# A change to a kernel

A Trainium2 kernel in raw Bass. Each change is traced through the code before it is run; then its result is given, and at the end why.

## The kernel

This version passes the check below. Parts that the changes do not touch are left out, as marked.

~~~python
import numpy as np
import concourse.bass as bass
from concourse import mybir
from concourse.alu_op_type import AluOpType as ALU
from contextlib import ExitStack
F32 = mybir.dt.float32
F32R = mybir.dt.float32r
BF16 = mybir.dt.bfloat16
ACT = mybir.ActivationFunctionType
AX = mybir.AxisListType
P = 128
IMAGES, C, HH, WW = 16, 64, 32, 32
L = HH * WW
HALF = L // 2
PAIRS = IMAGES // 2
# ... lines 16 to 20 left out
PW = WW + 2
# ... lines 22 to 40 left out
NPACK = _at
# ... lines 42 to 44 left out
    def link(self, ins):
        self.k += 1
        ins.then_inc(self.sem, 1)
        self.eng.wait_ge(self.sem, self.base + self.k)
# ... lines 49 to 55 left out
def need(eng, sem, value):
    if not (isinstance(value, int) and value <= 0):
        eng.wait_ge(sem, value)
# ... lines 59 to 62 left out
def build(nc, x, pack, out):
    with ExitStack() as ctx:
        def sb(name, shape, dt=F32):
            return ctx.enter_context(nc.sbuf_tensor(name, shape, dt))
        X = sb("X", [P, PAIRS, L])
        W = sb("W", [P, NPACK])
# ... lines 69 to 75 stand in the diff
        MB = sb("MB", [P, 2, CHUNKS, 2], BF16)
        IB = sb("IB", [P, P], BF16)
        PS = ctx.enter_context(nc.psum_tensor("PS", [P, 8, HALF], F32))
        def mat(name, w=P):
            return W[:, OFF[name]:OFF[name] + w]
        def col(name, n=P):
            return W[0:n, OFF[name]:OFF[name] + 1]
        def bank(n):
            return PS[:, n, :]
        def two(n):
            return PS[:, n:n + 2, :].rearrange("p a b -> p (a b)")
# ... lines 87 to 94 left out
        at = [0]
# ... lines 96 to 113 left out
        SB = small(PAIRS)
        TB = small(PAIRS)
# ... lines 116 to 127 left out
        ONE = small(1)
        XS = RA
        ZS = RB[:, 0:PAIRS * L].rearrange("p (a n) -> p a n", a=PAIRS)
        TMP = RB[:, PAIRS * L:2 * PAIRS * L]
        G = [TMP[:, b * L:(b + 1) * L] for b in range(2)]
        AC = [TMP[:, (2 + b) * L:(3 + b) * L] for b in range(2)]
        def temp(n):
            k = [2 * n, 2 * n + 1]
            return [TMP[:, i * HALF:(i + 1) * HALF] if i < 16 else EX[:, (i - 16) * HALF:(i - 15) * HALF]
# ... lines 137 to 141 left out
        tB = list(zip(temp(5), temp(6)))
        tAB, tBB = [[TMP[:, k * L:(k + 2) * L].rearrange("p (j h m) -> p j h m", j=STATE, h=2)[:, :, h, :]
                     for h in range(2)] for k in (3, 5)]
# ... lines 145 to 155 stand in the diff
            return u[:, 1:HH + 1, 1:WW + 1]
        def stack(b, par, e):
            k = 2 * par + e
            k += 4 * ((b + 2) % 3)
            return R[:, k * L:(k + 1) * L]
        G3 = RA
        SLOTS = 4
        PT = [[RB[:, (2 * n + par) * L:(2 * n + par + 1) * L] for par in range(2)] for n in range(SLOTS)]
        SA = [[t[:, par * L:(par + 1) * L] for par in range(2)]
              for t in (RB[:, 8 * L:10 * L], RB[:, 10 * L:12 * L], EX)]
        V = [v.rearrange("p (c m) -> p c m", c=CHUNKS)
             for v in (RA[:, 4, :], RB[:, 12 * L:13 * L], RB[:, 13 * L:14 * L])]
        GB = [RB[:, 14 * L:15 * L], RA[:, 5, :], RA[:, 6, :]]
# ... lines 169 to 179 stand in the diff
        CG = 16
        D = RB[:, 0:PAIRS * L].rearrange("p (c g) -> p c g", c=C)
        AM = [[RB[:, PAIRS * L + (2 * n + a) * CG * P:PAIRS * L + (2 * n + a + 1) * CG * P]
               .rearrange("p (c m) -> p c m", c=CG) for a in range(2)] for n in range(2)]
        D1 = [EX[:, i * HALF:(i + 1) * HALF] for i in range(2)]
        HAT = [EX[:, i * HALF:(i + 1) * HALF].rearrange("p (c y) -> p c y", c=CG) for i in range(4)]
        HATV = W[:, OFF["e12"]:OFF["e12"] + HALF].rearrange("p (c y) -> p c y", c=CG)
        HATP = W[:, OFF["bc0"]:OFF["bc0"] + HALF].rearrange("p (c y) -> p c y", c=CG)
# ... lines 188 to 199 stand in the diff
            g3_dve g3_act hat_done hat_pool am_zero am_dve am_act tr_mm tr_act tr_dve s1_mm s1_copied s2_mm s2_copied
            bk_mm bk_act bk_dve pw_mm res_done stored""".split()
        s = {n: ctx.enter_context(nc.semaphore(n)) for n in names}
# ... lines 203 to 206 left out
        def transposed_out(copy, n):
            q, xb = divmod(n, 8)
            src = bank(2 + n % 4).rearrange("p (x a c) -> p x a c", x=4, a=2)
            dst = D.rearrange("p c (q a x) -> p q x a c", q=2, a=2)[:, q, 4 * xb:4 * xb + 4]
            for a in range(2):
                last = copy(dst[:, :, a], src[:, :, a])
            return last
        def back_out(copy, n):
            q, xb = divmod(n, 8)
            src = bank(n % 4).rearrange("p (x b y) -> p x b y", x=4, b=4)
            dst = S3[:, 4 * q:4 * q + 4, :].rearrange("p b (y x) -> p x b y", x=WW)[:, 4 * xb:4 * xb + 4]
            return copy(dst, src)
        @block.sync
        def _(sp):
            for p in range(PAIRS):
                sp.dma_start(X[:, p, :], xd[:, p, :]).then_inc(x_in[p], 16)
# ... lines 223 to 233 stand in the diff
                zh, zl = parts_of(q)
                for src, places in ((zh, ((0, 32), (0, 64))), (zl, ((64,), (32,)))):
                    if src is zl:
                        sp.wait_ge(s["lo_done"], 2 * q + 2)
                    for par in range(2):
                        for e in range(2):
                            for r in places[e]:
                                k = 2 * e + par
# ... lines 242 to 249 stand in the diff
            sp.wait_ge(s["stack_in"], 16 * NMOVES * (PAIRS + 1))
            for p in range(PAIRS - 1):
                sp.wait_ge(s["res_done"], 2 * p + 2)
                sp.dma_start(od[:, p, :], X[:, p, :]).then_inc(s["stored"], 16)
            for h in range(2):
                sp.wait_ge(s["res_done"], 2 * PAIRS - 1 + h)
                sp.dma_start(half(od, PAIRS - 1, h), half(X, PAIRS - 1, h)).then_inc(s["stored"], 16)
            sp.wait_ge(s["stored"], 16 * (PAIRS + 1))
        @block.vector
        def _(v):
            ch = Chain(v, s["dve_step"])
            link = ch.link
            def coefs_stat(lo=0, hi=PAIRS):
                for p in range(lo, hi):
                    i = v.bn_aggr(MV[:, p, :], BST[:, p, :, :].rearrange("p h k -> p (h k)"))
                link(i)
                mean, var = MV[:, lo:hi, 0], MV[:, lo:hi, 1]
                link(v.tensor_tensor(SQ[:, lo:hi], mean, mean, ALU.mult))
                v.tensor_tensor(var, var, SQ[:, lo:hi], ALU.add).then_inc(s["stat_ready"], 1)
            def coefs_var(nth, lo=0, hi=PAIRS):
                v.wait_ge(s["group_mm"], nth + 1)
                link(v.tensor_copy(GS[:, lo:hi].rearrange("p a b -> p (a b)"), PS[:, 7, 0:2 * (hi - lo)]))
                link(v.tensor_tensor(SQ[:, lo:hi], GS[:, lo:hi, 0], GS[:, lo:hi, 0], ALU.mult))
                link(v.tensor_tensor(VAR[:, lo:hi], GS[:, lo:hi, 1], SQ[:, lo:hi], ALU.subtract))
                v.tensor_scalar(VAR[:, lo:hi], VAR[:, lo:hi], EPS, None, ALU.add).then_inc(s["var_ready"], 1)
            def coefs_shift(nth, lo=0, hi=PAIRS):
                v.wait_ge(s["pow_done"], nth + 1)
                v.scalar_tensor_tensor(SH[:, lo:hi], GS[:, lo:hi, 0], -1.0, SC[:, lo:hi], ALU.mult, ALU.mult)\
                    .then_inc(s["coef_ready"], 1)
                v.wait_ge(s["coef_ready"], nth + 1)
            def coefs(nth, lo=0, hi=PAIRS):
                coefs_stat(lo, hi)
                coefs_var(nth, lo, hi)
                coefs_shift(nth, lo, hi)
# ... lines 284 to 332 left out
            v.wait_ge(s["exp_a"], 1)
            link(v.tensor_scalar(ANEG, AEXP, -1.0, None, ALU.mult))
            taps(5, 1)
            v.wait_ge(s["wdt_mm"], 1)
            v.tensor_copy(WDT[:, :], PS[:, 6, 0:P]).then_inc(s["setup_done"], 1)
            taps(6, 0)
            taps(7, 1)
            v.wait_ge(s["packed"], 16)
            link(v.tensor_copy(IB[:, :], mat("ident")))
            for par in range(2):
# ... lines 343 to 347 left out
                if par:
                    i.then_inc(s["wout_done"], 1)
# ... lines 350 to 359 left out
            def inputs(p, h):
# ... lines 361 to 364 left out
                v.tensor_tensor(PS[:, 1:3, :], PS[:, 1:3, :], both, ALU.mult).then_inc(s["b_read"], 1)
            def scan(p, h):
# ... lines 367 to 369 left out
                for j in range(STATE):
                    first = 0.0 if h == 0 else tB[0][j][:, HALF - 1:HALF]
                    i = v.tensor_tensor_scan(tB[h][j], tA[h][j], bank(1 + j), first, ALU.mult, ALU.add)
                i.then_inc(s["scan_done"], 1)
            def outputs(p, h):
# ... lines 375 to 377 left out
                v.tensor_tensor(tAB[h], PS[:, 3:5, :], tBB[h], ALU.mult).then_inc(s["c_read"], 1)
# ... lines 379 to 414 left out
            v.wait_ge(s["sums_done"], 2 * PAIRS)
            link(v.tensor_tensor(MV, XSUM[:, :, 0, :], XSUM[:, :, 1, :], ALU.add))
            v.tensor_scalar(MV, MV, 1.0 / L, None, ALU.mult).then_inc(s["stat_ready"], 1)
# ... lines 418 to 428 left out
            v.tensor_reduce(BS, BM, AX.X, ALU.add).then_inc(s["stat_ready"], 1)
            v.wait_ge(s["group_mm"], BN1 + 1)
            link(v.tensor_copy(BT[:, 0:2], PS[:, 7, 0:2]))
            link(v.tensor_tensor(BT[:, 2:3], BT[:, 0:1], BT[:, 0:1], ALU.mult))
            link(v.tensor_tensor(BT[:, 3:4], BT[:, 1:2], BT[:, 2:3], ALU.subtract))
            v.tensor_scalar(BT[:, 3:4], BT[:, 3:4], EPS, None, ALU.add).then_inc(s["var_ready"], 1)
            v.wait_ge(s["pow_done"], BN1 + 1)
            link(v.tensor_tensor(BT[:, 5:6], BT[:, 4:5], col("gamma"), ALU.mult))
            link(v.tensor_tensor(BT[:, 6:7], BT[:, 5:6], BT[:, 0:1], ALU.mult))
            link(v.tensor_tensor(BT[:, 6:7], col("beta"), BT[:, 6:7], ALU.subtract))
# ... lines 439 to 451 stand in the diff
                v.wait_ge(s["conv_mm"], 2 * p + h + 1)
                v.scalar_tensor_tensor(YF[b][:, q], bank(h), 0.0, GF[b][:, q], ALU.max, ALU.add)\
                    .then_inc(s["y1_done"], 1)
            def add1(p, b):
                for h in range(2):
                    v.wait_ge(s["w1_mm"], 2 * p + h + 1)
                    v.scalar_tensor_tensor(half(X, p, h), bank(4 + h), col("b11"), half(X, p, h),
                                           ALU.add, ALU.add).then_inc(s["x1_done"], 1)
                v.wait_ge(s["x1_done"], 2 * p + 2)
# ... lines 461 to 473 stand in the diff
                need(v, s["lo_done"], 2 * q + h - 1)
                v.scalar_tensor_tensor(EF[h], bank(6 + h), OMA, EQ[h], ALU.mult, ALU.add).then_inc(s["zf_done"], 1)
            def biased(q, c):
                v.wait_ge(s["asm_mm"], 2 * q + c + 1)
                ba = mat("ba").unsqueeze(1).to_broadcast([P, CHUNKS // 2, P])
# ... lines 479 to 491 left out
            def maximum(q, n, h):
                par, tile = divmod(n, CHUNKS)
                v.wait_ge(s["s_mm"], 32 * q + 2 * n + h + 1)
                v.tensor_reduce(MX[:, par, tile, h:h + 1], bank(2 + h), AX.X, ALU.max)\
                    .then_inc(s["s_read"], 1)
            def both_parts(q, par):
                v.wait_ge(s["s_read"], 32 * q + 16 * par + 16)
                need(v, s["mrow_mm"], 4 * q - 2 + 2 * par)
                v.tensor_reduce(MXX[:, par, :, 0], MX[:, par], AX.X, ALU.max)
                link(v.tensor_reduce(MB[:, par, :, 0], MX[:, par], AX.X, ALU.max))
                link(v.tensor_reduce(MXX[:, par, :, 1], MB[:, par, :, 0:1], AX.X, ALU.max, negate=True))
                with nc.allow_low_precision(reason="the second part of a maximum in two bf16 parts"):
                    v.tensor_reduce(MB[:, par, :, 1], MXX[:, par], AX.X, ALU.add).then_inc(s["m_ready"], 1)
# ... lines 505 to 508 left out
            def residual(p, h):
                v.tensor_tensor(half(X, p, h), bank(6 + h), half(X, p, h), ALU.add).then_inc(s["x2_done"], 1)
# ... lines 511 to 516 left out
            def attend(p, b, lead=True, lag=True, v0=9, extra={}):
                for n in range(2 * CHUNKS):
                    if n in extra:
                        extra[n]()
                    if lead:
# ... lines 522 to 534 left out
                        if n == 13:
                            both_parts(p + 1, 0)
                    if n in (4, 5):
                        add_first(p, b, n - 4)
                    if lag:
                        if n in (7, 8):
                            scaled(p - 1, n - 7)
                            residual(p - 1, n - 7)
                        if n in (9, 14):
# ... lines 544 to 581 stand in the diff
                                                 15: lambda: coefs_shift(GN2B, 3, PAIRS)})
            with v.Fori(0, 2) as k:
                ch.enter(k, 3 * 6)
                for c in range(3):
                    attend(3 * k + c + 1, (c + 1) % 3)
                ch.leave(2)
            grid = mat("grid", WW).unsqueeze(1).to_broadcast([P, CG, WW])
            def hat(g, a):
                w = HAT[2 * min(g, 1) + a]
                tv = mat(("thy", "thx")[a], C)[:, g * CG:(g + 1) * CG].unsqueeze(2).to_broadcast([P, CG, WW])
# ... lines 592 to 652 left out
            for n in range(16):
# ... lines 654 to 660 left out
                if n in (5, 6, 9, 10):
                    at = 2 * (n % 4 - 1)
# ... lines 663 to 666 left out
            with v.Fori(0, PAIRS // 2) as k:
                for j in range(4):
                    v.wait_ge(s["pw_mm"], 4 * k + j + 1)
                    v.tensor_tensor(half(X, 2 * k + j // 2, j % 2), bank(4 + j),
                                    half(X, 2 * k + j // 2, j % 2), ALU.add).then_inc(s["res_done"], 1)
        @block.scalar
        def _(a):
# ... lines 674 to 676 left out
            a.wait_ge(s["packed_early"], 16)
            act(AEXP, W[:, OFF["al0"]:OFF["al0"] + STATE], ACT.Exp).then_inc(s["exp_a"], 1)
            a.preload_act_table_set("silu_and_others")
            def first(p, b):
                a.wait_ge(s["xz_mm"], 2 * p + 1)
                need(a, s["silux_done"], p - 1)
                act(AC[b], two(2 * b), ACT.Identity, bias=col("cb"), scale=col("cw3")).then_inc(s["tap_done"], 1)
# ... lines 684 to 688 left out
            def soft_parts(p, h):
# ... lines 690 to 692 left out
                act(tE[h], bank(7), ACT.Abs, bias=col("bdt")).then_inc(s["dta_read"], 1)
                need(a, s["da_done"], n - 1)
                need(a, s["dtx_done"], n - 1)
                act(tM[h], bank(7), ACT.Relu, bias=col("bdt")).then_inc(s["dt_read"], 1)
            def soft(p, h):
                n = 2 * p + h
                a.wait_ge(s["dta_read"], n + 1)
                act(tE[h], tE[h], ACT.Exp, scale=-1.0).then_inc(s["e_done"], 1)
# ... lines 701 to 703 left out
                act(bank(0), tE[h], ACT.Identity, bias=ONE).then_inc(s["u_done"], 1)
# ... lines 705 to 716 left out
            a.wait_ge(s["setup_done"], 1)
# ... lines 718 to 734 left out
            def inverse_sd(p, h):
# ... lines 736 to 739 left out
                act(tR[h], tR[h], ACT.Exp, scale=-0.5).then_inc(s["r_done"], 1)
            def sums0(p, h):
# ... lines 742 to 748 left out
                i.then_inc(s["sums_done"], 1)
# ... lines 750 to 773 left out
            with a.Fori(2, PAIRS - 1) as p:
# ... lines 775 to 778 left out
            turn(PAIRS - 1, 0, lead=False)
            turn(PAIRS - 1, 1, lead=False)
            square(PAIRS - 1, 1)
# ... lines 782 to 800 stand in the diff
                act(EQ[h], bank(6 + h), ACT.Identity, bias=AB, scale=col("a12"))
                act(bank(6 + h), bank(6 + h), ACT.Relu, bias=col("b12")).then_inc(s["z_read"], 1)
            def high_z(q, h):
                if h == 0:
                    need(a, s["stack_in"], 16 * NMOVES * q)
                a.wait_ge(s["zf_done"], 2 * q + h + 1)
                act(parts_of(q)[0][:, h * HALF:(h + 1) * HALF], EF[h], ACT.Copy).then_inc(s["hi_done"], 1)
            def probs(p, n):
                j, par = STEPS[n]
                slot = PT[j % SLOTS][par]
# ... lines 811 to 818 left out
                for h in range(2):
                    a.wait_ge(s["t_mm"], 32 * p + 2 * n + h + 1)
                    act(slot[:, h * HALF:(h + 1) * HALF], bank(4 + h), ACT.Exp).then_inc(s["p_ready"], 1)
            def max_rows(q, b, par):
                for h in range(2):
                    a.wait_ge(s["mrow_mm"], 4 * q + 2 * par + h + 1)
                    act(stack(b, par, 0)[96:98, h * HALF:(h + 1) * HALF], PS[96:98, 6 + h, :],
                        ACT.Copy).then_inc(s["m_copied"], 1)
            def product_out(p, h):
# ... lines 828 to 830 left out
                act(OT[h], bank(h), ACT.Copy).then_inc(s["acc_read"], 1)
            def inverse(p, h):
# ... lines 833 to 836 left out
                act(bank(6 + h), bank(6 + h), ACT.Exp, scale=-1.0).then_inc(s["rec_done"], 1)
            def attend(p, b, lead=True, lag=True):
                for n in range(2 * CHUNKS):
                    if n == 15 and lead:
                        max_rows(p + 1, (b + 1) % 3, 0)
                    probs(p, n)
                    if n == 1:
                        max_rows(p, b, 1)
                    if n in (2, 3) and lead:
                        parts(p + 2, n - 2)
                    if n in (2, 3) and lag:
                        product_out(p - 1, n - 2)
                    if n in (4, 5) and lead:
                        high_z(p + 2, n - 4)
# ... lines 851 to 857 stand in the diff
                    high_z(q, h)
            max_rows(0, 0, 0)
            attend(0, 0, lag=False)
            with a.Fori(0, 2) as k:
                for c in range(3):
                    attend(3 * k + c + 1, (c + 1) % 3)
            attend(PAIRS - 1, 1, lead=False)
            def normed3(p):
                act(G3[:, p, :], X[:, p, :], ACT.Identity, scale=SC[:, p:p + 1], bias=SH[:, p:p + 1])\
                    .then_inc(s["g3_act"], 1)
            a.wait_ge(s["coef_ready"], GN3A + 1)
# ... lines 869 to 876 left out
            def place(g, q):
# ... lines 878 to 881 left out
                act(AM[g % 2][0][r, :, 32 * q:32 * q + 32], HAT[2 * min(g, 1)][r], ACT.Relu,
                    bias=ONE[r] if g >= 2 else 0.0).then_inc(s["am_act"], 1)
            a.wait_ge(s["add_done"], 6 * (PAIRS - 1))
            a.wait_ge(s["add_dve"], 6)
            for n in list(range(8)) + list(range(8, 16, 2)):
                if n == 8:
# ... lines 888 to 891 left out
                    a.wait_ge(s["coef_ready"], GN3B + 1)
# ... lines 893 to 907 left out
        def _(g):
            ch = Chain(g, s["pool_step"])
            link = ch.link
            def power(nth, lo=0, hi=PAIRS):
                g.wait_ge(s["var_ready"], nth + 1)
                if nth == BN1:
                    g.tensor_tensor(BT[:, 4:5], BT[:, 3:4], MHALF[:, 0:1], ALU.pow).then_inc(s["pow_done"], 1)
# ... lines 915 to 921 stand in the diff
                    .then_inc(s["g_ready"], 1)
            def add_bias(p):
                g.wait_ge(s["g_ready"], p + 1)
                g.tensor_scalar(X[:, p, :], X[:, p, :], 1.0, col("lnb"), ALU.mult, ALU.add).then_inc(s["xb_done"], 1)
            power(IN_A, 0, 1)
            g.wait_ge(s["coef_ready"], IN_A + 1)
            normal(0)
            power(IN_B, 1, 3)
            g.wait_ge(s["coef_ready"], IN_B + 1)
# ... lines 931 to 935 left out
            g.wait_ge(s["coef_ready"], IN_C + 1)
# ... lines 937 to 943 left out
            g.wait_ge(s["coef_ready"], IN_D + 1)
            normal(6)
            add_bias(5)
# ... lines 947 to 956 stand in the diff
                g.wait_ge(s["dt_read"], n + 1)
                link(g.tensor_tensor(tM[h], tM[h], tU[h], ALU.add))
                g.tensor_tensor(tM[h], tM[h], tE[h], ALU.subtract).then_inc(s["dt_done"], 1)
# ... lines 960 to 976 left out
            with g.Fori(2, PAIRS) as p:
                ch.enter(p - 2, 4)
                soft(p, 0)
                output(p - 1, 1)
                soft(p, 1)
# ... lines 982 to 1000 stand in the diff
                m = min(q, PAIRS - 1)
                g.tensor_scalar(GB[q % 3], X[:, m, :], SC[:, m:m + 1], SH[:, m:m + 1], ALU.mult, ALU.add)\
                    .then_inc(s["gb_ready"], 1)
            def low_z(q):
                for h in range(2):
# ... lines 1006 to 1008 left out
                    cols = slice(h * HALF, (h + 1) * HALF)
                    zh, zl = parts_of(q)
                    g.tensor_tensor(zl[:, cols], EF[h], zh[:, cols], ALU.subtract).then_inc(s["lo_done"], 1)
            def sums(p):
                for j in range(2, CHUNKS):
# ... lines 1014 to 1023 left out
                    if j == 6 and p == 0:
                        g.wait_ge(s["coef_ready"], GN2B + 1)
                        normed(3)
            def clear(k):
                g.memset(RB[:, k * L:(k + 1) * L], 0.0).then_inc(s["am_zero"], 1)
            def minus(b):
                for par in range(2):
                    g.memset(stack(b, par, 1)[96:98, :].bitcast(F32), -1.0).then_inc(s["minus_done"], 1)
# ... lines 1032 to 1045 stand in the diff
                if 0 < p < PAIRS - 2:
                    normed(p + 3)
                if p == PAIRS - 1:
                    power(GN3A, 0, PAIRS - 2)
# ... lines 1050 to 1070 left out
            for gr in (2, 3):
# ... lines 1072 to 1076 left out
                g.tensor_tensor(HAT[2], HAT[2], HATP, ALU.subtract).then_inc(s["hat_pool"], 1)
                g.wait_ge(s["hat_pool"], gr - 1)
        @block.tensor
        def _(t):
            mm = t.matmul
            def group(nth, lo=0, hi=PAIRS):
                t.wait_ge(s["stat_ready"], nth + 1)
                if nth == BN1:
                    i = mm(PS[:, 7, 0:2], mat("batch"), BS)
                else:
                    i = mm(PS[:, 7, 0:2 * (hi - lo)], mat("pairs"), MV[:, lo:hi].rearrange("p a b -> p (a b)"))
                i.then_inc(s["group_mm"], 1)
# ... lines 1089 to 1101 left out
            t.wait_ge(s["packed_early"], 16)
            group(IN_A, 0, 1)
            t.wait_ge(s["coef_ready"], IN_A + 1)
# ... lines 1105 to 1116 left out
            t.wait_ge(s["packed"], 16)
            mm(PS[:, 6, 0:P], W[0:2 * RANK, OFF["dtl"]:OFF["dtl"] + P],
               W[0:2 * RANK, OFF["dtr"]:OFF["dtr"] + P]).then_inc(s["wdt_mm"], 1)
# ... lines 1120 to 1122 left out
            t.wait_ge(s["setup_done"], 1)
            t.wait_ge(s["silux_done"], 1)
            def dt(p, h):
                n = 2 * p + h
                need(t, s["dt_read"], n)
                mm(bank(7), WDT[:, :], half(XS, p, h)).then_inc(s["dt_mm"], 1)
# ... lines 1129 to 1134 left out
            def project_out(p, h):
# ... lines 1136 to 1138 left out
                mm(bank(5), mat("wout"), tY[h]).then_inc(s["o_mm"], 1)
            def variance(p, h):
# ... lines 1141 to 1143 left out
                mm(bank(6), mat("mean64"), tQ[h]).then_inc(s["v_mm"], 1)
# ... lines 1145 to 1160 left out
            turn(0, 0, lag=False)
            t.wait_ge(s["wout_done"], 1)
            turn(0, 1)
            with t.Fori(1, PAIRS - 1) as p:
                turn(p, 0)
                turn(p, 1)
            turn(PAIRS - 1, 0, lead=False)
            turn(PAIRS - 1, 1, lead=False)
            project_out(PAIRS - 1, 1)
            variance(PAIRS - 1, 1)
# ... lines 1171 to 1200 stand in the diff
                    if isinstance(q, int) and q < 2:
                        need(t, s["v_done"], 2 * q)
                    else:
                        t.wait_ge(s["m_copied"], 4 * q - 4)
                mm(bank(6 + h), mat("e12"), GB[b][:, h * HALF:(h + 1) * HALF]).then_inc(s["z_mm"], 1)
            def values(q, b, h):
                if isinstance(q, int) and q < 2:
                    t.wait_ge(s["zf_done"], 4 * q + 1 + h)
                else:
                    t.wait_ge(s["x2_done"], 2 * q - 3 + h)
                for c in range(CHUNKS // 2):
                    at = h * HALF + c * P
                    i = mm(PS[:, 6 + h, c * P:(c + 1) * P], GB[b][:, at:at + P], mat("wa"))
                i.then_inc(s["asm_mm"], 1)
            def rows(q, b, n, h):
                par, tile = divmod(n, CHUNKS)
                if n == 0 and h == 0:
                    t.wait_ge(s["stack_in"], 16 * NMOVES * q + 16 * NMOVES)
                need(t, s["s_read"], 32 * q + 2 * n + h - 1)
                mm(bank(2 + h), stack(b, par, 0)[0:96, tile * P:(tile + 1) * P],
                   stack(b, par, 1)[0:96, h * HALF:(h + 1) * HALF]).then_inc(s["s_mm"], 1)
            def max_rows(q, par):
                if par == 0:
                    t.wait_ge(s["v_done"], 2 * q + 2)
                t.wait_ge(s["m_ready"], 2 * q + par + 1)
                for h in range(2):
                    if par:
                        t.wait_ge(s["m_copied"], 4 * q + h + 1)
                    for c in range(4):
                        i = mm(PS[96:98, 6 + h, c * P:(c + 1) * P], MB[:, par, 4 * h + c, :], IB[:, :])
                    i.then_inc(s["mrow_mm"], 1)
            def scores(p, b, n):
# ... lines 1233 to 1235 left out
                for h in range(2):
                    need(t, s["p_ready"], 32 * p + 2 * n + h - 1)
                    mm(bank(4 + h), stack(b, par, 1)[0:98, j * P:(j + 1) * P],
                       stack(b, par, 0)[0:98, h * HALF:(h + 1) * HALF]).then_inc(s["t_mm"], 1)
# ... lines 1240 to 1250 left out
            def sums(p, b, h):
# ... lines 1252 to 1259 left out
                else:
                    t.wait_ge(s["zf_done"], 2 * p + 7 + h)
# ... lines 1262 to 1267 left out
            def attend(p, b, lead=True, lag=True, first=False):
                for n in range(2 * CHUNKS):
# ... lines 1270 to 1279 left out
                    if n == 2 and not lead:
                        t.wait_ge(s["m_copied"], 4 * PAIRS)
                        group(GN3A, 0, PAIRS - 2)
                    if n in (2, 3) and lead:
                        operands(p + 2, (b + 2) % 3, n - 2)
                    if n in (5, 6) and lag:
                        sums(p - 1, (b + 2) % 3, n - 5)
                    v0 = 7 if first else 9
                    if n in (v0, v0 + 1) and lead:
                        values(p + 1, (b + 1) % 3, n - v0)
                    if n == 12 and first:
                        t.wait_ge(s["v_done"], 4)
# ... lines 1292 to 1320 stand in the diff
            t.wait_ge(s["minus_done"], 5)
            with t.Fori(0, 2) as k:
                for c in range(3):
                    attend(3 * k + c + 1, (c + 1) % 3)
            attend(PAIRS - 1, 1, lead=False)
# ... lines 1326 to 1331 left out
            for n in range(16):
# ... lines 1333 to 1345 left out
                for c in range(4):
                    xx = 4 * xb + c
                    src = G3[:, 4 * q:4 * q + 4, :].rearrange("p b (y x) -> p x (b y)", x=WW)[:, xx]
# ... lines 1349 to 1378 left out
            for n in range(16):
# ... lines 1380 to 1382 left out
                for c in range(4):
                    xx = 4 * xb + c
                    src = E[:, xx, 2 * q:2 * q + 2, :].rearrange("p a c -> p (a c)")
# ... lines 1386 to 1389 left out
            for j in range(4):
                mm(bank(4 + j), mat("wpw"), half(S3, j // 2, j % 2)).then_inc(s["pw_mm"], 1)
            with t.Fori(1, PAIRS // 2) as k:
                for j in range(4):
                    t.wait_ge(s["res_done"], 4 * k + j - 3)
                    mm(bank(4 + j), mat("wpw"), half(S3, 2 * k + j // 2, j % 2)).then_inc(s["pw_mm"], 1)
def _packed(w):
    pack = np.zeros((P, NPACK + 9 * P), np.float32)
# ... lines 1398 to 1401 left out
    def column(name, v, n=2):
        pack[:n * len(v), OFF[name]] = np.tile(v, n)
# ... lines 1404 to 1412 left out
    pack[:, OFF["ba"]:OFF["ba"] + P] = np.tile(w["L2_conv_ba"], 2)[None]
# ... lines 1414 to 1426 left out
    for name, key in (("cb", "L0_conv_conv_b"), ("bdt", "L0_conv_b_dt"), ("dpar", "L0_conv_D_param"),
                      ("lng", "L0_conv_ln_g"), ("lnb", "L0_conv_ln_b"), ("gamma", "L1_conv_gamma"),
                      ("beta", "L1_conv_beta"), ("b11", "L1_conv_b_1x1"), ("wdw", "L3_conv_w_dw")):
# ... lines 1430 to 1432 left out
    pack[:, OFF["b12"]] = np.concatenate([np.tile(w["L2_conv_b%d" % e], 2) for e in (1, 2)])
# ... lines 1434 to 1443 left out
def kernel(**inputs):
# ... lines 1445 to 1449 left out
    args = [nc.dram_tensor(n, a.shape, F32, kind="ExternalInput").ap() for n, a in arrays.items()]
    args.append(nc.dram_tensor("out", arrays["x"].shape, F32, kind="ExternalOutput").ap())
    build(nc, *args)
    return run_bass_kernel_spmd(nc, [arrays], core_ids=[0]).results[0]["out"]
~~~

## The check

Each version is built for the chip and then run in the instruction-level simulator with its race detector on. The run must end, and the outputs must be finite and agree with the reference within bounds. A version can fail by a data race, a semaphore race, a deadlock, NaN or inf, wrong values, a read of memory that it has not written, or a refusal by the build. The simulator fills memory that was never written with NaN and refuses most reads of bytes that still belong to an earlier tile.

## Change 1, to the kernel above

~~~diff
--- before.py
+++ after.py
@@ -69,7 +69,8 @@
         RA = sb("RA", [P, PAIRS, L])
         RB = sb("RB", [P, 2 * PAIRS * L])
         R = sb("R", [P, 12 * L], F32R)
-        WS = sb("WS", [P, 2, 9, P], F32R)
+        WS = sb("WS", [P, 2, L], F32R)
+        WC = sb("WC", [P, 9, C])
         WDT = sb("WDT", [P, P])
         SM = sb("SM", [P, 512])
         EX = sb("EX", [P, 2 * L])
@@ -145,11 +146,9 @@
         tQ = temp(7)
         tR = temp(8)
         tY = temp(9)
-        LBP = TMP[:, 4 * L:4 * L + 9 * P]
-        def padded(n):
-            return R[:, n * PW * PW:(n + 1) * PW * PW].rearrange("p (a c) -> p a c", a=PW)
-        UH, UL = [padded(0), padded(1)], [padded(2), padded(3)]
-        UF = [TMP[:, b * L:(b + 1) * L] for b in range(2)]
+        PLANES = RB[:, 0:4 * PW * PW].rearrange("p (n a c) -> p n a c", n=4, a=PW)
+        UA, UB = [PLANES[:, b] for b in range(2)], [PLANES[:, 2 + b] for b in range(2)]
+        OF_A, OF_B = slice(0, C), slice(C, P)
         GF = [TMP[:, (2 + b) * L:(3 + b) * L] for b in range(2)]
         YF = [TMP[:, (4 + b) * L:(5 + b) * L] for b in range(2)]
         def inner(u):
@@ -169,11 +168,15 @@
         OT = [RA[:, 7, 0:HALF], RA[:, 7, HALF:L]]
         EQ, EF = [[RA[:, i, h * HALF:(h + 1) * HALF] for h in range(2)] for i in (0, 2)]
         ZEARLY = [R[:, i * L:(i + 1) * L] for i in (5, 6)]
-        ZLATE = [WS[:, i, :, :].rearrange("p a b -> p (a b)")[:, 0:L] for i in range(2)]
+        ZLATE = [WS[:, i, :] for i in range(2)]
         def parts_of(q):
             return ZEARLY if isinstance(q, int) and q < 2 else ZLATE
-        PER = 27
-        FILLS = {(6, 0): (4, 19), (6, 1): (9, 0), (7, 0): (9, 0), (7, 1): (10, 0)}
+        SLOTS1 = 9
+        FILLS = {5: (3, 7), 6: (0, 12), 7: (0, 13)}
+        def fills_at(p, slot):
+            first, count = FILLS[p]
+            start = sum(c for q, (_, c) in FILLS.items() if q < p)
+            return [start + j for j in range(count) if first + j * (SLOTS1 - first) // count == slot]
         STEPS = [(0, 0), (1, 0), (0, 1), (1, 1)] + [(j, par) for j in range(2, CHUNKS) for par in range(2)]
         LAST = [2, 3] + list(range(5, 2 * CHUNKS, 2))
         NMOVES = 12
@@ -188,12 +191,12 @@
         E = RA.rearrange("p b n -> p (b n)").rearrange("p (x g c) -> p x g c", g=4, c=C)
         S3 = RB[:, 0:PAIRS * L].rearrange("p (b n) -> p b n", b=PAIRS)
         IN_A, IN_B, IN_C, IN_D, GN1, BN1, GN2A, GN2B, GN3A, GN3B = range(10)
-        names = """packed_early packed lbp_in zero_done exp_a wdt_mm wout_done setup_done dve_step act_step pool_step
+        names = """packed_early packed wc_in edges_done exp_a wdt_mm wout_done setup_done dve_step act_step pool_step
             stat_ready group_mm var_ready pow_done coef_ready
             g_ready xb_done xz_mm tap_done taps_done silux_done siluz_done
             dt_mm b_mm c_mm o_mm v_mm e_done dta_read u_done dt_read nd_done ln_done dt_done dtx_done
             b_read da_done scan_done c_read hc_done y_done sq_done r_done normed0 blk0_done sums_done
-            u_ready g1_ready uh_done ul_done conv_mm y1_done w1_mm x1_done
+            g1_ready ua_done ub_first ub_done shifted_even shifted_odd conv_mm y1_done w1_mm x1_done
             minus_done gb_ready z_mm z_read zf_done hi_done lo_done stack_in asm_mm asm_done v_part v_done
             s_mm s_read m_ready
             mrow_mm m_copied t_mm p_ready pv_done first_added add_done add_dve sum_mm ln_sum rec_done acc_read x2_done
@@ -223,11 +226,27 @@
                 if p == 0:
                     sp.dma_start(W[:, NLATE:NPACK], pack[:, NLATE:NPACK]).then_inc(s["packed_early"], 16)
             sp.dma_start(W[:, 0:NLATE], pack[:, 0:NLATE]).then_inc(s["packed"], 16)
-            sp.dma_start(LBP, pack[:, NPACK:NPACK + 9 * P]).then_inc(s["lbp_in"], 16)
+            taps9 = pack[:, NPACK:NPACK + 9 * P].rearrange("p (t m) -> p t m", t=9)
+            low_a, low_b = taps9[OF_A, :, 0:C], taps9[OF_B, :, C:P]
+            sp.dma_start(WC[OF_A, 0:3], low_a[:, 0:3]).then_inc(s["wc_in"], 16)
+            sp.dma_start(WC[OF_B, 0:3], low_b[:, 3:6]).then_inc(s["wc_in"], 16)
+            sp.dma_start(WC[OF_A, 3:6], low_a[:, 3:6]).then_inc(s["wc_in"], 16)
+            sp.dma_start(WC[OF_B, 3:6], low_b[:, 0:3]).then_inc(s["wc_in"], 16)
+            sp.dma_start(WC[OF_A, 6:9], low_a[:, 6:9]).then_inc(s["wc_in"], 16)
+            sp.dma_start(WC[OF_B, 6:9], low_b[:, 6:9]).then_inc(s["wc_in"], 16)
+            def shifts(p):
+                b = p % 2
+                rows = slice(PW, PW * PW)
+                to = slice(0, (PW - 1) * PW)
+                for u, done, src, dst in ((UA, "ua_done", OF_A, OF_B), (UB, "ub_done", OF_B, OF_A)):
+                    flat = u[b].rearrange("p a c -> p (a c)")
+                    if done == "ub_done" and p == 0:
+                        sp.wait_ge(s["ub_first"], 1)
+                    else:
+                        sp.wait_ge(s[done], p + 1 if done == "ua_done" else p)
+                    sp.dma_start(flat[dst, to], flat[src, rows])                        .then_inc(s["shifted_odd" if b else "shifted_even"], 16)
             def stacked(q, b):
                 need(sp, s["t_mm"], 32 * q - 64)
-                if isinstance(q, int) and q == 1:
-                    sp.wait_ge(s["conv_mm"], 2 * PAIRS)
                 if isinstance(q, int) and q == 2:
                     sp.wait_ge(s["stack_in"], 32 * NMOVES)
                 sp.wait_ge(s["hi_done"], 2 * q + 2)
@@ -242,8 +261,14 @@
                                 sp.dma_start(stack(b, par, e)[r:r + CR, :].bitcast(F32),
                                              src[k * CR:(k + 1) * CR, :].bitcast(F32))\
                                     .then_inc(s["stack_in"], 16)
-            for q in range(3):
-                stacked(q, q)
+            sp.wait_ge(s["edges_done"], 3)
+            for p in range(6):
+                shifts(p)
+            stacked(0, 0)
+            shifts(6)
+            shifts(7)
+            stacked(1, 1)
+            stacked(2, 2)
             with sp.Fori(1, 3) as k:
                 for c in range(3):
                     stacked(3 * k + c, c)
@@ -439,13 +464,6 @@
             link(v.tensor_scalar(SB, SC, BT[:, 5:6], None, ALU.mult))
             v.tensor_scalar(TB, SH, BT[:, 5:6], BT[:, 6:7], ALU.mult, ALU.add).then_inc(s["coef_ready"], 1)
             v.wait_ge(s["coef_ready"], BN1 + 1)
-            def low(p, b):
-                if isinstance(p, int) and p == 0:
-                    v.wait_ge(s["u_ready"], 1)
-                v.wait_ge(s["uh_done"], p + 1)
-                need(v, s["conv_mm"], 2 * p - 2)
-                v.tensor_tensor(inner(UL[b]), UF[b].rearrange("p (y x) -> p y x", y=HH), inner(UH[b]),
-                                ALU.subtract).then_inc(s["ul_done"], 1)
             def relu(p, b, h):
                 v.wait_ge(s["g1_ready"], p + 1)
                 q = slice(h * HALF, (h + 1) * HALF)
@@ -461,13 +479,6 @@
                 for h in range(2):
                     i = stats(p, h)
                 return i
-            def turn1(p, b, lead=True, lag=True):
-                if lead:
-                    low(p + 1, 1 - b)
-                relu(p, b, 0)
-                relu(p, b, 1)
-                if lag:
-                    return add1(p - 1, 1 - b)
             def operands(q, h):
                 v.wait_ge(s["z_read"], 2 * q + h + 1)
                 need(v, s["hi_done"], 2 * q + h - 1)
@@ -544,38 +555,47 @@
                             end_stats(p - 1, n // 14)
                 if lead:
                     both_parts(p + 1, 1)
-            low(0, 0)
-            turn1(0, 0, lag=False)
-            with v.Fori(0, 2) as k:
-                turn1(2 * k + 1, 1)
-                turn1(2 * k + 2, 0)
-            coefs(GN2A, 0, 3)
-            low(6, 0)
-            relu(5, 1, 0)
+            v.wait_ge(s["edges_done"], 3)
+            v.tensor_scalar(inner(UB[0])[OF_B], X[OF_B, 0, :].rearrange("p (y x) -> p y x", y=HH),
+                            SB[OF_B, 0:1], TB[OF_B, 0:1], ALU.mult, ALU.add).then_inc(s["ub_first"], 1)
+            for p in range(4):
+                if p:
+                    i = add1(p - 1, (p - 1) % 2)
+                if p == 3:
+                    link(i)
+                    coefs_stat(0, 3)
+                relu(p, p % 2, 0)
+                if p == 3:
+                    coefs_var(GN2A, 0, 3)
+                relu(p, p % 2, 1)
+            coefs_shift(GN2A, 0, 3)
+            add1(3, 1)
             for h in range(2):
                 operands(0, h)
-            relu(5, 1, 1)
-            add1(4, 0)
-            low(7, 1)
+            relu(4, 0, 0)
+            relu(4, 0, 1)
             for c in range(2):
                 biased(0, c)
                 negative(0, 0, c)
                 positive(0, 0, c)
-            for h in range(2):
-                operands(1, h)
             at = 0
-            for (p, h), (count, _) in FILLS.items():
-                for n in range(at, at + count):
-                    maximum(0, *divmod(n, 2))
-                    if n == 17:
-                        both_parts(0, 0)
-                at += count
-                if h == 1 and p == 7:
-                    both_parts(0, 1)
-                relu(p, p % 2, h)
-                if h == 1 and p == 6:
-                    add1(5, 1)
-            add1(6, 0)
+            for p in (5, 6, 7):
+                for k in range(SLOTS1):
+                    if k == 3:
+                        add1(p - 1, (p - 1) % 2)
+                    if k == 6:
+                        relu(p, p % 2, 0)
+                    if (p, k) == (6, 5):
+                        operands(1, 0)
+                    if (p, k) == (6, 6):
+                        operands(1, 1)
+                    for n in fills_at(p, k):
+                        maximum(0, *divmod(n, 2))
+                        if n == 17:
+                            both_parts(0, 0)
+                        if n == 31:
+                            both_parts(0, 1)
+                relu(p, p % 2, 1)
             link(add1(7, 1))
             attend(0, 0, lag=False, v0=7, extra={8: lambda: coefs_stat(3, PAIRS),
                                                  13: lambda: coefs_var(GN2B, 3, PAIRS),
@@ -782,19 +802,16 @@
             inverse_sd(PAIRS - 1, 1)
             sums0(PAIRS - 1, 0)
             sums0(PAIRS - 1, 1)
-            def high(p, b):
-                a.wait_ge(s["u_ready"], p + 1)
+            def natural(p, u, of, done):
                 need(a, s["conv_mm"], 2 * p - 2)
-                act(inner(UH[b]), UF[b].rearrange("p (y x) -> p y x", y=HH), ACT.Copy)\
-                    .then_inc(s["uh_done"], 1)
-            a.wait_ge(s["zero_done"], 1)
+                act(inner(u[p % 2])[of], X[of, p, :].rearrange("p (y x) -> p y x", y=HH), ACT.Identity,
+                    scale=SB[of, p:p + 1], bias=TB[of, p:p + 1]).then_inc(s[done], 1)
+            a.wait_ge(s["edges_done"], 3)
             a.wait_ge(s["coef_ready"], BN1 + 1)
-            act(inner(UH[0]), X[:, 0, :].rearrange("p (y x) -> p y x", y=HH), ACT.Identity,
-                scale=SB[:, 0:1], bias=TB[:, 0:1]).then_inc(s["uh_done"], 1)
-            high(1, 1)
-            with a.Fori(1, 3) as k:
-                high(2 * k, 0)
-                high(2 * k + 1, 1)
+            natural(0, UA, OF_A, "ua_done")
+            for p in range(1, 6):
+                natural(p, UA, OF_A, "ua_done")
+                natural(p, UB, OF_B, "ub_done")
             def parts(q, h):
                 a.wait_ge(s["z_mm"], 2 * q + h + 1)
                 need(a, s["zf_done"], 2 * q + h - 1)
@@ -851,7 +868,10 @@
                     if n in (5, 6) and lag:
                         inverse(p - 1, n - 5)
             for q in range(2):
-                high(6 + q, q)
+                if q:
+                    for p in (6, 7):
+                        natural(p, UA, OF_A, "ua_done")
+                        natural(p, UB, OF_B, "ub_done")
                 for h in range(2):
                     parts(q, h)
                 for h in range(2):
@@ -915,7 +935,6 @@
                 else:
                     g.tensor_tensor(SC[:, lo:hi], VAR[:, lo:hi], MHALF[:, lo:hi], ALU.pow)\
                         .then_inc(s["pow_done"], 1)
-            g.memset(R[:, 0:4 * PW * PW].bitcast(F32), 0.0).then_inc(s["zero_done"], 1)
             def normal(p):
                 need(g, s["xz_mm"], 2 * p - 2)
                 g.tensor_scalar(G[p % 2], X[:, p, :], SC[:, p:p + 1], SH[:, p:p + 1], ALU.mult, ALU.add)\
@@ -947,10 +966,6 @@
             normal(7)
             add_bias(6)
             add_bias(7)
-            g.wait_ge(s["lbp_in"], 16)
-            link(g.tensor_copy(WS[:, 0, :, :].rearrange("p a b -> p (a b)"), LBP))
-            link(g.tensor_tensor(WS[:, 1, :, :].rearrange("p a b -> p (a b)"), LBP,
-                                 WS[:, 0, :, :].rearrange("p a b -> p (a b)"), ALU.subtract))
             def soft(p, h):
                 n = 2 * p + h
                 g.wait_ge(s["ln_done"], n + 1)
@@ -982,19 +997,17 @@
                 output(p, 0)
                 ch.leave(PAIRS - 2)
             output(PAIRS - 1, 1)
+            g.wait_ge(s["sums_done"], 10)
+            for edge in (PLANES[:, :, 0, :], PLANES[:, :, PW - 1, :], PLANES[:, :, 1:PW - 1, 0:PW:PW - 1]):
+                g.memset(edge, 0.0).then_inc(s["edges_done"], 1)
             power(GN1)
             power(BN1)
             g.wait_ge(s["coef_ready"], BN1 + 1)
-            def u1(p):
-                need(g, s["ul_done"], p - 1)
-                g.tensor_scalar(UF[p % 2], X[:, p, :], SB[:, p:p + 1], TB[:, p:p + 1], ALU.mult, ALU.add)\
-                    .then_inc(s["u_ready"], 1)
             def g1(p):
                 need(g, s["y1_done"], 2 * p - 2)
                 g.tensor_scalar(GF[p % 2], X[:, p, :], SC[:, p:p + 1], SH[:, p:p + 1], ALU.mult, ALU.add)\
                     .then_inc(s["g1_ready"], 1)
-            for p in range(7):
-                u1(p)
+            for p in range(5):
                 g1(p)
             def normed(q):
                 need(g, s["asm_mm"], 2 * q - 4)
@@ -1032,14 +1045,15 @@
                     need(g, s["minus_done"], 2 * b + par)
             power(GN2A, 0, 3)
             g.wait_ge(s["coef_ready"], GN2A + 1)
-            for q in range(3):
-                normed(q)
-            u1(7)
+            normed(0)
+            g1(5)
+            normed(1)
             low_z(0)
+            normed(2)
+            g1(6)
             g1(7)
             low_z(1)
             g.wait_ge(s["lo_done"], 4)
-            g.wait_ge(s["conv_mm"], 2 * PAIRS)
             minus(1)
             g.wait_ge(s["y1_done"], 2 * PAIRS)
             for p in range(PAIRS):
@@ -1171,30 +1185,47 @@
             group(GN1)
             group(BN1)
             t.wait_ge(s["coef_ready"], BN1 + 1)
-            def conv(p, b, h, extra={}):
-                if h == 0:
-                    t.wait_ge(s["uh_done"], p + 1)
-                need(t, s["y1_done"], 2 * p + h - 1)
-                rows = HH // 2
-                for n in range(PER):
-                    w, u = ((0, UH), (1, UH), (0, UL))[n // 9]
-                    if h == 0 and n == 18:
-                        t.wait_ge(s["ul_done"], p + 1)
-                    y, xx = divmod(n % 9, 3)
-                    for step in extra.get(n, ()):
+            BAND = HH // 2
+            def conv_out(of, h):
+                return PS[of, h, :].rearrange("p (y x) -> p y x", y=BAND)
+            def rows01(p, h, dx):
+                b = p % 2
+                y = slice(h * BAND, (h + 1) * BAND)
+                mm(conv_out(OF_A, h), WC[:, dx, :], UA[b][:, y, dx:dx + WW], start=(h == 0 and dx == 0),
+                   stop=(h == 1 and dx == 2))
+                return mm(conv_out(OF_B, h), WC[:, 3 + dx, :], UB[b][:, y, dx:dx + WW],
+                          start=(h == 0 and dx == 0), stop=(h == 1 and dx == 2))
+            def rows2(p, dx):
+                b = p % 2
+                for of, u in ((OF_A, UA), (OF_B, UB)):
+                    for h in range(2):
+                        k = (OF_A, OF_B)[h]
+                        y = h * BAND + 2 - (k is not of)
+                        i = mm(conv_out(of, h), WC[k, 6 + dx, :], u[b][k, y:y + BAND, dx:dx + WW],
+                               start=(h == 1 and dx == 0), stop=(h == 0 and dx == 2))
+                return i
+            def pointwise(p, b, h):
+                t.wait_ge(s["y1_done"], 2 * p + h + 1)
+                need(t, s["x1_done"], 2 * p + h - 1)
+                mm(bank(4 + h), mat("w11"), YF[b][:, h * HALF:(h + 1) * HALF]).then_inc(s["w1_mm"], 1)
+            def turn1(p, extra={}):
+                t.wait_ge(s["shifted_odd" if p % 2 else "shifted_even"], 32 * (p // 2) + 32)
+                for k in range(SLOTS1):
+                    if k == 3 and p:
+                        pointwise(p - 1, (p - 1) % 2, 0)
+                        pointwise(p - 1, (p - 1) % 2, 1)
+                    for step in extra.get(k, ()):
                         step()
-                    i = mm(bank(h).rearrange("p (y x) -> p y x", y=rows), WS[:, w, n % 9, :],
-                           u[b][:, h * rows + y:h * rows + y + rows, xx:xx + WW], start=(n == 0), stop=(n == PER - 1))
-                i.then_inc(s["conv_mm"], 1)
-            def pointwise(p, b, h, ahead=True):
-                t.wait_ge(s["y1_done"], 2 * p + 3 if ahead else 2 * p + h + 1)
-                mm(bank(4 + h), mat("w11"), YF[b][:, h * HALF:(h + 1) * HALF]).then_inc(s["w1_mm"], 1)
-            def turn1(p, b, lag=True, extra=({}, {})):
-                conv(p, b, 0, extra[0])
-                conv(p, b, 1, extra[1])
-                if lag:
-                    pointwise(p - 1, 1 - b, 0)
-                    pointwise(p - 1, 1 - b, 1)
+                    if k < 3:
+                        need(t, s["y1_done"], 2 * p - 1)
+                        rows01(p, 0, k)
+                    elif k < 6:
+                        need(t, s["y1_done"], 2 * p)
+                        i = rows2(p, k - 3)
+                    else:
+                        i = rows01(p, 1, k - 6)
+                    if k in (5, 8):
+                        i.then_inc(s["conv_mm"], 1)
             def operands(q, b, h):
                 if h == 0:
                     t.wait_ge(s["gb_ready"], q + 1)
@@ -1292,29 +1323,21 @@
                         group(GN2B, 3, PAIRS)
                     if n == 14 and lead:
                         max_rows(p + 1, 0)
-            turn1(0, 0, lag=False)
-            with t.Fori(0, 2) as k:
-                turn1(2 * k + 1, 1)
-                turn1(2 * k + 2, 0)
-            turn1(5, 1, extra=({18: [lambda: group(GN2A, 0, 3)]},
-                               {18: [lambda: t.wait_ge(s["coef_ready"], GN2A + 1), lambda: operands(0, 0, 0)],
-                                20: [lambda: operands(0, 0, 1)]}))
-            extras, at = {(6, 0): {2: [lambda: values(0, 0, 0)], 5: [lambda: values(0, 0, 1)],
-                                   16: [lambda: operands(1, 1, 0)], 18: [lambda: operands(1, 1, 1)]}}, 0
-            for key, (count, start) in FILLS.items():
-                for j in range(count):
-                    extras.setdefault(key, {}).setdefault(start + j * (PER - start) // count, [])\
-                        .append(lambda m=at + j: rows(0, 0, *divmod(m, 2)))
-                at += count
-            extras[7, 1].setdefault(22, []).extend([lambda: t.wait_ge(s["zf_done"], 4), lambda: max_rows(0, 0)])
-            turn1(6, 0, extra=(extras[6, 0], extras[6, 1]))
-            conv(7, 1, 0, extras[7, 0])
-            conv(7, 1, 1, extras[7, 1])
-            for p in (6, 7):
-                for h in range(2):
-                    if p == 7:
-                        t.wait_ge(s["x1_done"], 13 + h)
-                    pointwise(p, p % 2, h, p == 6)
+            t.wait_ge(s["wc_in"], 6 * 16)
+            extras = {3: {8: [lambda: group(GN2A, 0, 3)]},
+                      4: {3: [lambda: t.wait_ge(s["coef_ready"], GN2A + 1), lambda: operands(0, 0, 0)],
+                          4: [lambda: operands(0, 0, 1)]},
+                      5: {1: [lambda: values(0, 0, 0)], 2: [lambda: values(0, 0, 1)]},
+                      6: {3: [lambda: operands(1, 1, 0)], 4: [lambda: operands(1, 1, 1)]},
+                      7: {6: [lambda: t.wait_ge(s["zf_done"], 4), lambda: max_rows(0, 0)]}}
+            for p in FILLS:
+                for k in range(SLOTS1):
+                    for m in fills_at(p, k):
+                        extras[p].setdefault(k, []).append(lambda m=m: rows(0, 0, *divmod(m, 2)))
+            for p in range(PAIRS):
+                turn1(p, extras.get(p, {}))
+            for h in range(2):
+                pointwise(7, 1, h)
             t.wait_ge(s["minus_done"], 1)
             t.wait_ge(s["x1_done"], 2 * PAIRS)
             attend(0, 0, lag=False, first=True)
~~~

### Trace

1. The diff, in order.
   - Tiles: `WS` shrinks to [P,2,L]; new `WC` [P,9,C] in F32.
   - `PLANES` on RB[0:4624] gives `UA`/`UB`, replacing `UH`/`UL` in R and `UF`.
   - `ZLATE`, `FILLS`, `fills_at`, and the semaphores wc_in, edges_done, ua_done, ub_first, ub_done, shifted_even/odd.
   - Sync: six `WC` loads, `shifts(p)`, and `stacked` without its conv_mm wait.
   - Vector: `low` removed, `ub_first` added, loop over p rebuilt.
   - Scalar: `natural` replaces `high`.
   - Pool: R memset, LBP split and `u1` removed; edge memsets added; `g1`/`normed`/`low_z` reordered; conv_mm wait before `minus(1)` removed.
   - Tensor: `rows01`, `rows2`, `pointwise`, `turn1`, extras.

2. Space. The known tiles per partition are X 32768, RA 32768, RB 65536, R 49152, WS 8192, WC 2304, WDT 512, SM 2048, EX 8192, MB 64, IB 256: 201792 bytes. W needs 4·NPACK more, and NPACK is in left-out lines. Growth is 8192+2304−9216 = 1280 bytes. About 212,800 bytes are usable, so W may have about 2750 columns. The total cannot be formed; a small risk remains.

3. Convolution mapping. UA holds image A natural in partitions 0–63 and the same shifted up a row in 64–127; UB is the mirror. `WC[OF_A,0:3]` is tap row 0, `WC[OF_B,0:3]` is tap row 1, so `rows01` on UA gives rows 0 and 1. `WC[:,3+dx]` holds tap 1 in A (shifted) and tap 0 in B (natural), right for UB. `rows2`, h=0: k=OF_A; UA natural y=2..17; UB in A is shifted, y=1..16, i.e. natural 2..17. For h=1, k=OF_B: UA shifted y=17..32 is natural 18..33; UB natural 18..33. The shift writes rows 0..32, so row 32 is the last needed. All nine taps agree.

4. Flags. Does each bank open and close its group once? Bank 0 opens in `rows01(p,0,0)` and closes in `rows2` dx=2; bank 1 opens in `rows2` (h==1, dx==0) and closes in `rows01(p,1,2)`. Outputs at partitions 0–63 and 64–127 are different quadrants, and the Trainium skill's PSUM page says zero regions are bank × written quadrants, so neither start clears the other's bits. In `rows2` row tile A writes only bank 0 and row tile B only bank 1, so two half-height row tiles never share a bank. Operands are F32 SBUF, outputs 512 fp32: legal.

5. Who writes PLANES before the first read? Edge memsets cover row 0, row 33, and columns 0 and 33 of rows 1–32, disjoint. `natural` fills interiors for UA p=0.. and UB p≥1; DVE's `ub_first` fills UB p=0. Scalar, vector and sync all wait edges_done 3. Shift source rows 1..33 are therefore written. Do edges trample ZS? 4624 columns reach pair 4; the pool waits `sums_done` ≥ 10, two per pair for pairs 0–4. The bodies reading ZS are left out; no printed line shows a later reader. Interiors come after coef_ready BN1, which follows sums_done 16.

6. Plane reuse. `natural(p)` waits conv_mm ≥ 2p−2, which is all of pair p−2 (increments at k=5 and k=8). Middle trip p=4: conv_mm ≥ 6, pairs 0..2 done. The shift for p waits ua_done p+1, or ub_done p since pair 0 of UB counts on ub_first: p=1 waits ub_done 1. Can a DMA still be reading the source? Pair p−2's turn waited for its shift, so no.

7. Shifted semaphores. Each parity gains 32 per pair; p=0 waits 32, p=2 waits 64, p=7 waits 128. Could pair p+2 feed pair p's wait? Its DMA is issued only after `natural(p+2)`, which waits for pair p's convolution, which waited first. Each wait needs the full total. wc_in at 96 is all six loads.

8. PSUM readers. k<3 waits y1_done 2p−1 (bank 0 of p−1 read), k≥3 waits 2p (bank 1). `pointwise(p)` waits x1_done 2p+h−1, the reader of bank 4+h for p−1. YF[b] for p: `add1(p-2)` precedes `relu(p)` on DVE, having waited w1_mm, so the tensor engine's read is done. GF: `need(y1_done, 2p-2)` covers p−2.

9. Deadlock around pair 3. DVE: add1(2) waits w1_mm 6, given in turn1(3) k=3, which needs y1_done 6: relu(2) is done. coefs_stat; relu(3,0) waits conv_mm 7 (k=5); group at k=8; coefs_var; relu(3,1) conv_mm 8. Pool reaches `power(GN2A)` after g1(4), needing y1_done 6. add1(3) waits w1_mm 8 from turn1(4) k=3, before that slot's coef_ready step. operands(0) at k=3,4 then meet z_read: scalar has passed natural(5), which needs conv_mm 8. Closed. `link(i)` orders coefs_stat behind the last bn_stats.

10. Pair 5: values wait zf_done 1,2; biased waits asm_mm. `rows` m=0 at k=3 waits stack_in 192: sync passes shifts(5), then stacked(0) with hi_done 2 and lo_done 2; Pool reaches low_z(0) after g1(5), needing y1_done 8. fills_at(5) gives slots 3,3,4,5,6,7,8; pair 6 m=7..18; pair 7 m=19..31: 32 in all, each in the same order on both engines. Row m waits s_read m−1; row 14 at (6,5) needs 13, and maximum 12 is in slot 3.

11. Pairs 6 and 7. shifts(6) and (7) sit behind stacked(0) only; natural(6) needs conv_mm 10, natural(7) 12, before parts(1). z_mm 3 comes in turn1(6) k=3, after turn1(5) finished, so natural(7) is not stuck. DVE operands(1,0) at (6,5) needs lo_done 1. g1_ready 7 and 8 come from g1(6), g1(7) with y1_done 10 and 12. max_rows(0,0) at (7,6) needs m_ready 1, from m=17 in (6,7), and zf_done 4 from (6,6). The final pointwise needs y1_done 16 and x1_done 14. No cycle.

12. Removed conv_mm waits. stack(1) is R[0:4L], where UH/UL used to lie; the planes are now in RB, so nothing remains to guard. PT on RB[0:8L] is written after t_mm, behind every convolution on the tensor queue. minus(1) needs minus_done 2 after one memset: the earlier increment that the tensor's waits of 1 and 5 imply is left out and untouched. ZLATE columns are written by high_z and low_z before stacked reads them.

13. X hazards. add1(p) writes X[p] after w1_mm, which follows conv p, hence natural(p), and relu's g1_ready. Both readers are ordered.

14. Forecast. No fault follows from the printed lines. The riskiest access is the shift DMA overwriting a plane half that the tensor engine read two pairs earlier; `need(a, s["conv_mm"], 2 * p - 2)` ahead of `ua_done`/`ub_done` closes it. What remains uncertain is the left-out readers of ZS and the size of W. A pass is expected.

Verdict before the run: it passes the check (chance of passing: 82 in 100).

### Result

The version passed the check. It also gave the right result on a Trainium2 chip.

## Why change 1 passed

A near version failed with a semaphore race:

~~~text
SemaphoreRace: PE (I-4273) waits for semaphore $151 shifted >= 32, which can be met by SP (I-70) (incremented it to 16), SP (I-72) (incremented it to 32) and also by SP (I-74) (incremented it to 48), SP (I-76) (incremented it to 64): on hardware the wait may pass after either.
~~~

From that version to this one:

~~~diff
--- before.py
+++ after.py
@@ -197,5 +197,5 @@
             dt_mm b_mm c_mm o_mm v_mm e_done dta_read u_done dt_read nd_done ln_done dt_done dtx_done
             b_read da_done scan_done c_read hc_done y_done sq_done r_done normed0 blk0_done sums_done
-            g1_ready ua_done ub_first ub_done shifted conv_mm y1_done w1_mm x1_done
+            g1_ready ua_done ub_first ub_done shifted_even shifted_odd conv_mm y1_done w1_mm x1_done
             minus_done gb_ready z_mm z_read zf_done hi_done lo_done stack_in asm_mm asm_done v_part v_done
             s_mm s_read m_ready
@@ -245,5 +245,5 @@
                     else:
                         sp.wait_ge(s[done], p + 1 if done == "ua_done" else p)
-                    sp.dma_start(flat[dst, to], flat[src, rows]).then_inc(s["shifted"], 16)
+                    sp.dma_start(flat[dst, to], flat[src, rows])                        .then_inc(s["shifted_odd" if b else "shifted_even"], 16)
             def stacked(q, b):
                 need(sp, s["t_mm"], 32 * q - 64)
@@ -581,7 +581,7 @@
             at = 0
             for p in (5, 6, 7):
-                first, count = FILLS[p]
-                add1(p - 1, (p - 1) % 2)
                 for k in range(SLOTS1):
+                    if k == 3:
+                        add1(p - 1, (p - 1) % 2)
                     if k == 6:
                         relu(p, p % 2, 0)
@@ -1210,5 +1210,5 @@
                 mm(bank(4 + h), mat("w11"), YF[b][:, h * HALF:(h + 1) * HALF]).then_inc(s["w1_mm"], 1)
             def turn1(p, extra={}):
-                t.wait_ge(s["shifted"], 32 * p + 32)
+                t.wait_ge(s["shifted_odd" if p % 2 else "shifted_even"], 32 * (p // 2) + 32)
                 for k in range(SLOTS1):
                     if k == 3 and p:
~~~

What the near version broke was the hand-over of shifted planes from sync to the tensor engine. Two plane buffers let pair 1's copies be in flight beside pair 0's: `need(a, s["conv_mm"], 2 * p - 2)` asks for nothing at p = 0 or 1.

The near version counted all copies on one `shifted`, with `t.wait_ge(s["shifted"], 32 * p + 32)`. Its message shows that SP (I-70) and (I-72) bring it to 32, while (I-74) and (I-76) raise it to 64. Sync issues `shifts(0)` and then `shifts(1)`, two copies each, so the first two are pair 0's and the next two pair 1's. So a wait for 32 could be met by parts of both. The DMA skill page states the rule: two DMAs in flight on one semaphore can fill each other's count.

Here `.then_inc(s["shifted_odd" if b else "shifted_even"], 16)` gives each buffer its own count. Pair p+2's copies follow `natural(p+2)`, which waits for conv_mm 2p+2, all of pair p. Pair p's turn had by then passed its wait for `32 * (p // 2) + 32`, exactly the two copies of each same-parity pair so far. For p = 0 that is 32, and the next even copies come only after conv_mm 2.

The diff also moves `add1(p - 1, (p - 1) % 2)` to k == 3, which has no part in the reported race. By the printed code the old place was a second fault: row 9, in slot 1 of pair 6, needs s_read 8, so maximum 7, which would stand behind `add1(5, 1)`, and that waits for w1_mm 12 from slot 3 of the same turn.

The trace in hindsight. The forecast was right. Step 7 decided it: it asked whether pair p+2 could feed pair p's wait, and closed that with the conv_mm wait of `natural`. It did not spell out that the split by parity is what keeps pair p+1 away, which is the near version's fault.

Step 2 rested on the unprinted NPACK, step 5 on the left-out readers of ZS, and step 12 on a left-out earlier increment of minus_done. The simulator pass settles that the build found space and that no race was reported there; the right result on the chip agrees.

To carry over. When DMA copies into alternating buffers signal a consumer, check for each wait whether a later pair's copies can be in flight on the same semaphore before that wait has passed and before the copies it counts have completed; one count per buffer, with reuse held behind the consumer, closes it.
